# A change to a kernel

A Trainium2 kernel in raw Bass. Each change is traced through the code before it is run; then its result is given, and at the end why.

## The inputs

From the reference program:

~~~python
kernel_name = 'mk_conv_preact_d4_conv_nchw8_r4_9a688d'
~~~

The reference program's inputs, by name, type and shape:

~~~text
x: float32 [32, 8, 64, 64]
L0_conv_K_local: float32 [8, 1, 3, 3]
L0_conv_Wp: float32 [32, 8, 3, 3]
L0_conv_bp: float32 [32]
L0_conv_Wu: float32 [8, 32, 1, 1]
L0_conv_bu: float32 [8]
L0_conv_Wg1: float32 [8, 24, 3, 3]
L0_conv_bg1: float32 [8]
L0_conv_Wg2: float32 [8, 8, 1, 1]
L0_conv_bg2: float32 [8]
L1_conv_weight: float32 [8, 8, 3, 3]
L1_conv_bias: float32 [8]
L2_conv_fc0_w: float32 [4, 10, 4]
L2_conv_fc0_b: float32 [40]
L2_conv_w_w: float32 [4, 4, 10, 10]
L2_conv_w_b: float32 [4, 40]
L2_conv_sp_w1: float32 [4, 4, 10, 10, 12, 12, 2]
L2_conv_sp_w2: float32 [4, 4, 10, 10, 12, 12, 2]
L2_conv_betas: float32 [4, 4]
L2_conv_fc1_w: float32 [4, 32, 10]
L2_conv_fc1_b: float32 [128]
L2_conv_fc2_w: float32 [4, 2, 32]
L2_conv_fc2_b: float32 [8]
L3_conv_weight: float32 [8, 8, 3, 3]
L3_conv_bias: float32 [8]
~~~

## The kernel

This version passes the check below. Parts that the changes do not touch are left out, as marked.

~~~python
import math
from contextlib import ExitStack
import numpy as np
import concourse.bass as bass
from concourse import mybir
F32 = mybir.dt.float32
ALU = mybir.AluOpType
ACT = mybir.ActivationFunctionType
AX = mybir.AxisListType
B, C, H, W = 32, 8, 64, 64
HID = 32
G, SC, WID = 4, 2, 10
M1 = 12
NX = 2 * M1
# ... lines 15 to 17 left out
ROW = B * W
ROWP = B * WP
ROW2 = B * 2 * W
HP = 68
NB = 512
BPB = NB // W
NQ = B // BPB
R1 = 3
WIN1 = 22
R2 = 13
WIN2 = 5
STEPS = 15
LOGI, EPS_C, BETA = 3.9, 0.3, 0.15
FLOOR = -1.0e15
UNITS, S2, B2 = 8, 2, 2
CH = G * WID
# ... lines 34 to 39 stand in the diff
    shift, row = np.zeros((H, 9)), np.zeros((H, 9))
    for h in range(H):
        po = (1.0 / (2 * H) + h * (1.0 - 1.0 / H) / (H - 1)) * math.pi
        sa, ca, sp, cp = math.sin(az), math.cos(az), math.sin(po), math.cos(po)
        for k in range(9):
            xx, yy = (k % 3 - 1) * math.pi / H, (k // 3 - 1) * math.pi / H
            x = sp * sa + ca * xx + cp * sa * yy
            y = -cp + sp * yy
# ... lines 48 to 51 left out
            row[h, k] = round(polar / math.pi * H - 0.5, 9)
# ... lines 53 to 58 left out
def sphere_plan():
    shift, row = sphere_taps()
    plan, masks = [], []
    for runs_in, runs_out in sphere_windows():
# ... lines 63 to 65 left out
        for n, h in enumerate(hs):
            for k in range(9):
                x0, y0 = math.floor(shift[h, k]), math.floor(row[h, k])
                wx, wy = shift[h, k] - x0, row[h, k] - y0
                for dx, fx in ((0, 1 - wx), (1, wx)):
                    for dy, fy in ((0, 1 - wy), (1, wy)):
                        if fx * fy == 0.0:
                            continue
                        y = min(max(y0 + dy, 0), H - 1)
# ... lines 75 to 85 left out
def constants():
# ... lines 87 to 90 left out
    c["gnmask"] = f(((p[:, None] % C) // 2 == (p[None, :] % C) // 2) / (2.0 * H * W))
# ... lines 92 to 110 left out
    w, ky = np.arange(W), np.arange(KY)
    kx = np.concatenate([np.arange(M1), np.arange(H - M1, H)])
    tw = 2 * np.pi * ((ky[:, None] * w[None, :]) % W) / W
    th = 2 * np.pi * ((kx[:, None] * np.arange(H)[None, :]) % H) / H
    a = np.zeros((B2, W, 2, B2, KY))
# ... lines 116 to 118 left out
    c["fw"] = f(a.reshape(PIX, 2 * B2 * KY))
    a = np.zeros((2, 2, H, 2, 2, NX))
# ... lines 121 to 123 left out
    c["fh"] = f(a.transpose(1, 2, 0, 3, 4, 5).reshape(128, 2, 4 * NX))
    c["ih"] = f(np.kron(np.eye(2), np.concatenate([np.cos(th), -np.sin(th)], 0)))
    a = np.zeros((2, B2, KY, B2, W))
    scale = np.where(ky == 0, 1.0, 2.0)[:, None] / (H * W)
    for b in range(B2):
        a[0, b, :, b], a[1, b, :, b] = scale * np.cos(tw), -scale * np.sin(tw)
    c["iw"] = f(a.reshape(2 * B2 * KY, PIX))
    g = np.zeros((3, H, B2, W))
    g[0], g[1], g[2] = np.linspace(0, 1, H)[:, None, None], np.linspace(0, 1, W), 1.0
    c["coords"] = f(g.reshape(3, H * PIX))
# ... lines 134 to 142 left out
    def sb(self, name, shape):
        return self.enter_context(self.nc.sbuf_tensor(f"{self.name}_{name}", shape, F32))
# ... lines 145 to 167 left out
def group_norm(nc, name, src, k, dst_pad=None, dst_plain=None, dst_twice=None, copy=None, nchw=False):
    with Phase(nc, name) as ph:
        T = 4
# ... lines 171 to 174 left out
        part = ph.sb("part", [128, 2, T, B])
        small = ph.sb("small", [128, 6, B])
        zero = ph.sb("zero", [32, ROWP])
        stat = ph.ps("stat", [128, 2, NB])
        loaded = [ph.sem(f"loaded{t}") for t in range(T)]
        mask_in, copied, stored, zeroed = ph.sem("mask_in"), ph.sem("copied"), ph.sem("stored"), ph.sem("zeroed")
        sums, means, centred, squared, sq_sums, variances, rooted, ready, step, twice = (
            ph.sem(n) for n in ("sums", "means", "centred", "squared", "sq_sums", "variances", "rooted", "ready", "step", "twice"))
        def img(ap):
            return ap.rearrange("p (b w) -> p b w", b=B)
# ... lines 185 to 187 left out
        with nc.Block() as block:
            @block.sync
            def _(sp):
# ... lines 191 to 202 left out
                if dst_pad is not None:
                    sp.wait_ge(zeroed, 2)
                    for z in dst_pad:
                        sp.dma_start(z[0], zero[0:C, :]).then_inc(stored, 16)
                        sp.dma_start(z[H + 1:HP].rearrange("h c f -> (h c) f"), zero[0:3 * C, :]).then_inc(stored, 16)
# ... lines 208 to 224 left out
            def _(pe):
                pe.wait_ge(mask_in, 16)
                for q, (come, gone) in enumerate(((sums, means), (sq_sums, variances))):
                    for t in range(T):
                        pe.wait_ge(come, t + 1)
                        mm = nc.tensor.matmul(stat[:, q, 0:B], mask[:, :], part[:, q, t, :], start=t == 0, stop=t == T - 1)
                    mm.then_inc(gone, 1)
# ... lines 232 to 241 left out
            def _(dve):
                if dst_pad is not None:
                    nc.vector.memset(xn[:, :, :], 0.0).then_inc(zeroed, 1)
                    nc.vector.memset(zero[:, :], 0.0).then_inc(zeroed, 1)
                    dve.wait_ge(zeroed, 2)
# ... lines 247 to 252 left out
                for t in range(T):
                    nc.vector.tensor_tensor(img(x[:, t, :]), img(x[:, t, :]), wide(stat[:, 0, 0:B], W, 2), ALU.subtract).then_inc(centred, 1)
# ... lines 255 to 258 left out
                nc.vector.tensor_scalar(small[:, 0, :], stat[:, 1, 0:B], 1e-5, None, ALU.add).then_inc(step, 1)
# ... lines 260 to 273 left out
def coupled_map(nc, k_local, k, xnp, cmp_):
    J = W // 2
    TILES = 2 * C
    with Phase(nc, "cml") as ph:
        line = ph.sb("line", [128, 2, ROW])
        drive = ph.sb("drive", [128, TILES, NB])
        grid = ph.sb("grid", [128, 4, NB])
        logis = ph.sb("logis", [128, TILES, NB])
        moved = ph.sb("moved", [128, TILES, NB])
# ... lines 283 to 289 left out
        acc = ph.ps("acc", [128, 8, NB])
        tables, inc, copied, step, zeroed = (ph.sem(n) for n in ("tables", "inc", "copied", "step", "zeroed"))
# ... lines 292 to 295 left out
        def half(ap, s):
            return ap.rearrange("p (b j s) -> p b j s", b=B, s=2)[:, :, :, s]
        def bj(ap):
            return ap.rearrange("p (b j) -> p b j", j=J)
        with nc.Block() as block:
            @block.sync
            def _(sp):
# ... lines 303 to 306 left out
                for c in range(C):
                    if c >= 2:
                        sp.wait_ge(copied, 2 * (c - 1))
                    for s in range(2):
                        sp.dma_start(line[64 * s:64 * s + 64, c % 2, :].rearrange("p (b w) -> p b w", b=B),
                                     xnp[1:H + 1, c, :].rearrange("h (b w) -> h b w", b=B)[:, :, 1:W + 1]).then_inc(lines[c % 2], 16)
                for c in range(C):
                    sp.wait_ge(spread, 4 * (c + 1))
                    sp.dma_start(cmp_[1:H + 1, c, :], out[:, c % 2, :]).then_inc(stored[c % 2], 16)
# ... lines 316 to 318 left out
            def _(act):
# ... lines 320 to 325 left out
                act.wait_ge(zeroed, 1)
# ... lines 327 to 331 left out
                for t in range(TILES):
# ... lines 333 to 336 left out
                    o = out[:, c % 2, :].rearrange("p (b w) -> p b w", b=B)[:, 16 * (t % 2):16 * (t % 2) + 16, 1:W + 1].rearrange("p b (j s) -> p b j s", s=2)
# ... lines 338 to 340 left out
            def _(dve):
                nc.vector.memset(moved[:, :, :], 0.0).then_inc(zeroed, 1)
# ... lines 343 to 402 left out
def nca(nc, wp, bp, wu, bu, k, xnp, ncp):
    K, MH, MO = 3 * (R1 + 2) * C, R1 * HID, R1 * C
    with Phase(nc, "nca") as ph:
        win = ph.sb("win", [K, 2, ROWP])
        hid = ph.sb("hid", [MH, 2, NB])
        out = ph.sb("out", [MO, 2, ROWP])
        wfull = ph.sb("wfull", [K, HID, 9])
        wmat = ph.sb("wmat", [K, R1, HID])
# ... lines 411 to 417 left out
        conv = ph.ps("conv", [MH, 4, NB])
        point = ph.ps("point", [MO, 4, NB])
        tables, step, mats_ready, zeroed = (ph.sem(n) for n in ("tables", "step", "mats_ready", "zeroed"))
# ... lines 421 to 423 left out
        with nc.Block() as block:
            @block.sync
            def _(sp):
# ... lines 427 to 443 left out
                sp.wait_ge(zeroed, 1)
# ... lines 445 to 453 left out
                sp.dma_start(ncp[H + 1:HP].rearrange("h c f -> (h c) f"), zero[:, :]).then_inc(border, 16)
                sp.wait_ge(border, 16)
            @block.vector
            def _(dve):
# ... lines 458 to 460 left out
                nc.vector.tensor_copy(zero[:, 0:1], zero[:, 0:1]).then_inc(zeroed, 1)
                dve.wait_ge(tables, 16 * 26)
                n = build_rows(nc, dve, tmp[:, :, :], wmat[:, :, :], wfull[:, :, :], mask1[:, :, :], step, 2)
# ... lines 464 to 466 left out
            def _(pe):
# ... lines 468 to 473 left out
                with pe.Fori(0, WIN1 // 2) as i:
                    for s in range(2):
                        pe.wait_ge(loaded[s], i * 48 + 48)
                        for q in range(NQ):
                            n = s * NQ + q
                            pe.wait_ge(hid_ready, i * QW + max(0, n - 3))
                            rhs = win[:, s, :].rearrange("p (b w) -> p b w", b=B)[:, q * BPB:(q + 1) * BPB, 0:W]
                            nc.tensor.matmul(conv[:, n % 4, :], wmat[:, :, :].rearrange("p h o -> p (h o)"), rhs, start=True, stop=True).then_inc(conv_done, 1)
# ... lines 482 to 485 left out
            def _(act):
                def sigmoid(i, n):
# ... lines 488 to 491 left out
                    o = out[:, s, :].rearrange("p (b w) -> p b w", b=B)[:, q * BPB:(q + 1) * BPB, 1:W + 1]
                    nc.scalar.activation(o, point[:, n % 4, :].rearrange("p (b w) -> p b w", w=W), ACT.Sigmoid, bias=buc[:, :]).then_inc(out_ready, 1)
# ... lines 494 to 502 left out
def gate(nc, wg1, bg1, wg2, bg2, k, xnp, cmp_, ncp, x0, x1):
    K, M = (R2 + 2) * C, R2 * C
    with Phase(nc, "gate") as ph:
        win = ph.sb("win", [K, 3, ROWP])
        mid = ph.sb("mid", [M, 3, ROW])
        hid = ph.sb("hid", [M, 2, NB])
        g = ph.sb("g", [M, 2, NB])
        prod = ph.sb("prod", [M, 2, NB])
        out = ph.sb("out", [M, ROW])
        wsrc = ph.sb("wsrc", [K, C, 27])
        wmat = ph.sb("wmat", [K, 9, R2, C])
# ... lines 514 to 519 left out
        conv = ph.ps("conv", [M, 4, NB])
        point = ph.ps("point", [M, 4, NB])
# ... lines 522 to 525 left out
        with nc.Block() as block:
            @block.sync
            def _(sp):
# ... lines 529 to 538 left out
                for v in range(WIN2):
                    r = v * R2
                    n = min(R2, H - r)
# ... lines 542 to 545 left out
                    if v:
                        m = min(R2, H - r + R2)
                        sp.dma_start(x1[r - R2:r].rearrange("h c f -> (h c) f"), out[:, :]).then_inc(stored, 16)
                    for i, t in enumerate((cmp_, ncp)):
                        sp.dma_start(mid[:, i, :].rearrange("p (b w) -> p b w", b=B),
                                     t[r + 1:r + 1 + R2].rearrange("h c (b w) -> (h c) b w", b=B)[:, :, 1:W + 1]).then_inc(mids, 16)
# ... lines 552 to 556 left out
                sp.dma_start(x1[r:H].rearrange("h c f -> (h c) f"), out[0:(H - r) * C, :]).then_inc(stored, 16)
# ... lines 558 to 565 left out
            def _(dve):
# ... lines 567 to 570 left out
                for src in range(3):
                    for kx in range(3):
                        n = build_rows(nc, dve, tmp[:, :, :], wmat[:, 3 * src + kx], wsrc[:, :, 9 * src + kx:9 * src + kx + 7:3], mask2[:, :, :], step, n)
                build_rows(nc, dve, None, w2mat[:, :, :], w2src[:, :, :], maskr[:, :, :], step, n)
                nc.vector.tensor_copy(w2mat[:, 0, 0:1], w2mat[:, 0, 0:1]).then_inc(mats_ready, 1)
                for v in range(WIN2):
                    dve.wait_ge(diff_ready, 2 * (v + 1))
                    for q in range(NQ):
                        n = v * NQ + q
                        cols = slice(q * NB, (q + 1) * NB)
                        dve.wait_ge(g_ready, n + 1)
                        nc.vector.tensor_tensor(prod[:, n % 2, :], g[:, n % 2, :], mid[:, 0, cols], ALU.mult).then_inc(scaled, 1)
# ... lines 583 to 585 left out
                        nc.vector.tensor_tensor(out[:, cols], prod[:, n % 2, :], mid[:, 2, cols], ALU.add).then_inc(out_ready, 1)
            @block.tensor
            def _(pe):
# ... lines 589 to 595 left out
                for v in range(WIN2):
                    pe.wait_ge(loaded, 48 * (v + 1))
                    for q in range(NQ):
# ... lines 599 to 601 left out
                        for src in range(3):
                            rows = win[:, src, :].rearrange("p (b w) -> p b w", b=B)
                            for kx in range(3):
                                mm = nc.tensor.matmul(conv[:, n % 4, :], wmat[:, 3 * src + kx].rearrange("p h o -> p (h o)"),
                                                      rows[:, q * BPB:(q + 1) * BPB, kx:kx + W],
                                                      start=src == 0 and kx == 0, stop=src == 2 and kx == 2)
                        mm.then_inc(conv_done, 1)
# ... lines 609 to 612 left out
            def _(act):
                act.wait_ge(mats_ready, 1)
                def sigmoid(n):
# ... lines 616 to 618 left out
                    nc.scalar.activation(g[:, n % 2, :], point[:, n % 4, :], ACT.Sigmoid, bias=b2c[:, :]).then_inc(g_ready, 1)
# ... lines 620 to 627 left out
def sphere_conv(nc, name, weight, bias, k, xn2, xin, xout, nchw=False):
# ... lines 629 to 632 left out
    with Phase(nc, name) as ph:
# ... lines 634 to 640 left out
        acc = ph.ps("acc", [104, 8, NB])
# ... lines 642 to 644 left out
        with nc.Block() as block:
            @block.sync
            def _(sp):
# ... lines 648 to 652 left out
                def store(v):
                    p = 0
                    for a, b in plan[v][1]:
                        src = res[p:p + (b - a) * C, v % 2, :]
                        if nchw:
                            for c in range(C):
                                sp.dma_start(xout[:, c, a:b, :].rearrange("b h w -> h b w"),
                                             res[p + c:p + (b - a) * C:C, v % 2, :].rearrange("p (b w) -> p b w", b=B)).then_inc(stored[v % 2], 16)
# ... lines 661 to 665 left out
                for v in range(wins):
# ... lines 667 to 669 left out
                    for a, b in plan[v][0]:
                        sp.dma_start(win[p:p + (b - a) * C, v % 2, :], xn2[a:b].rearrange("h c f -> (h c) f")).then_inc(loaded[v % 2], 16)
# ... lines 672 to 686 left out
            def _(dve):
# ... lines 688 to 703 left out
                for v, (_, outs, _) in enumerate(plan):
                    m = sum(b - a for a, b in outs) * C
                    dve.wait_ge(res_in[v % 2], 16 * sum(len(plan[u][1]) for u in range(v % 2, v + 1, 2)))
                    for q in range(NQ):
                        dve.wait_ge(acc_done, n + 1)
                        r = res[0:m, v % 2, q * NB:(q + 1) * NB]
# ... lines 710 to 713 left out
            def _(pe):
                n, at = 0, 0
                for v, (ins, outs, ps) in enumerate(plan):
# ... lines 717 to 719 left out
                    rows = win[:, v % 2, :].rearrange("p (b w) -> p b w", b=B)
                    for q in range(NQ):
                        if n >= 8:
                            pe.wait_ge(out_ready, n - 7)
                        for j, (d, _) in enumerate(ps):
                            mm = nc.tensor.matmul(acc[0:m, n % 8, :], mats[:, at + j].rearrange("p h o -> p (h o)")[:, 0:m],
                                                  rows[:, q * BPB:(q + 1) * BPB, d:d + W], start=j == 0, stop=j == len(ps) - 1)
                        mm.then_inc(acc_done, 1)
# ... lines 728 to 737 left out
        nc.vector.tensor_tensor(work[:, 4], work[:, 5], work[:, 3], ALU.add).then_inc(step, 1)
    else:
        act.wait_ge(step, 3)
        nc.scalar.activation(work[:, 1], work[:, 2], ACT.Exp).then_inc(step, 1)
        act.wait_ge(step, 4)
        nc.scalar.activation(work[:, 5], work[:, 1], ACT.Ln, bias=1.0).then_inc(step, 1)
        act.wait_ge(step, 6)
def spectral_layer(nc, layer, a, k, xn2, src, dst, mixed, modes, x2, x3):
# ... lines 746 to 762 stand in the diff
            hsig, hact = ph.sb("hsig", [128, 2, NB]), ph.sb("hact", [128, 2, NB])
            res = ph.sb("res", [16, H * PIX])
# ... lines 765 to 771 stand in the diff
        if swish:
            sig = ph.sb("sig", [128, 2, 4 * CS])
        if swish or last:
            beta = ph.sb("beta", [128, 6, G])
        pj, pz, pt, pw = (ph.ps(n, [128, 2, NB]) for n in ("pj", "pz", "pt", "pw"))
        tables, set_up, step = ph.sem("tables"), ph.sem("set_up"), ph.sem("step")
        chan_in, coef_in = [ph.sem("chan_in0"), ph.sem("chan_in1")], [ph.sem("coef_in0"), ph.sem("coef_in1")]
        both_out = [ph.sem("both_out0"), ph.sem("both_out1")]
        (j_done, z_done, t_done, w_done, h_done, j_out, sig_out, b_out, ta_out, td_out, c_out, d_out, m_out, turned_out,
         f_done, f_sig, f_act, p_done, p_out, res_in, res_out) = (ph.sem(n) for n in (
             "j_done", "z_done", "t_done", "w_done", "h_done", "j_out", "sig_out", "b_out", "ta_out", "td_out", "c_out", "d_out",
             "m_out", "turned_out", "f_done", "f_sig", "f_act", "p_done", "p_out", "res_in", "res_out"))
        n_tables = [0]
        with nc.Block() as block:
            @block.sync
            def _(sp):
# ... lines 788 to 796 stand in the diff
                            table(wv[s * C + 2 * g:s * C + 2 * g + 2, g, s, :], a["L2_conv_fc0_w"][g, :, 0:SC].rearrange("o i -> i o"))
                            table(wv[2 * C:2 * C + 2, g, s, :], a["L2_conv_fc0_w"][g, :, SC:SC + 2].rearrange("o i -> i o"))
                        else:
                            p = (g * S2 + s) * WID
                            table(wv[p:p + WID, g, s, :], a["L2_conv_w_w"][layer - 1, g].rearrange("o i -> i o"))
                for s in range(S2):
                    if first:
                        table(wv[2 * C + 2:2 * C + 3, :, s, :], a["L2_conv_fc0_b"].rearrange("(a g o) -> a g o", a=1, g=G))
                        table(chan[2 * C:KA, s, :], k["coords"])
                    else:
# ... lines 807 to 815 stand in the diff
                if last:
                    for g in range(G):
                        table(beta[32 * g:32 * g + 32, 0, 0:1], a["L2_conv_betas"][LAYERS - 1, g:g + 1].partition_broadcast(32))
                        for s in range(S2):
                            p = (g * S2 + s) * WID
                            table(f1[p:p + WID, s, FC * g:FC * g + FC], a["L2_conv_fc1_w"][g].rearrange("o i -> i o"))
                            table(f2[FC * g:FC * g + FC, s, s * C + 2 * g:s * C + 2 * g + 2], a["L2_conv_fc2_w"][g].rearrange("t o -> o t"))
                    for s in range(S2):
                        table(f1[CS:CS + 1, s, :], a["L2_conv_fc1_b"].rearrange("(a f) -> a f", a=1))
                        table(bcol[s * C:s * C + C, :], a["L2_conv_fc2_b"].rearrange("(f a) -> f a", a=1))
                CHAN_DMAS = S2 if first else 1
                def load_chan(u, s):
                    if first:
                        for t in range(S2):
                            sp.dma_start(chan[t * C:t * C + C, s, :].rearrange("p (h f) -> p h f", h=H),
                                         xn2[:, :, bass.ds(u * 4 * W + t * PIX, PIX)].rearrange("h c f -> c h f")).then_inc(chan_in[s], 16)
                    else:
                        sp.dma_start(chan[0:CS, s, :], src[bass.ds(u, 1)].rearrange("a p f -> (a p) f")).then_inc(chan_in[s], 16)
                def load_coef(u, s):
                    for half in range(2):
                        sp.dma_start(coef[2 * NX * half:2 * NX * (half + 1), s % ISL, :, :],
                                     mixed[:, :, half * 20:half * 20 + 20, bass.ds(u * 2 * SB, 2 * SB)].rearrange("r x c f -> (r x) c f")
                                     ).then_inc(coef_in[s % ISL], 16)
                def unit(i, s, more):
                    u = i * 2 + s
                    if last:
                        sp.wait_ge(res_out, u * 32)
                        for t in range(S2):
                            sp.dma_start(res[t * C:t * C + C, :].rearrange("p (h f) -> p h f", h=H),
                                         x2[:, :, bass.ds(u * 4 * W + t * PIX, PIX)].rearrange("h c f -> c h f")).then_inc(res_in, 16)
                    if not first and (more or (last and s == 0)):
                        sp.wait_ge(j_done, u * NJ + NJ)
                        load_coef(u + ISL, s + ISL)
                    if more:
                        sp.wait_ge(z_done, u * NZ + NZ)
                        load_chan(u + 2, s)
                    if last:
                        sp.wait_ge(p_out, u * NZ + NZ)
                        for t in range(S2):
                            sp.dma_start(x3[:, :, bass.ds(u * 4 * W + t * PIX, PIX)].rearrange("h c f -> c h f"),
                                         res[t * C:t * C + C, :].rearrange("p (h f) -> p h f", h=H)).then_inc(res_out, 16)
                        return
                    for q in range(4):
# ... lines 859 to 861 left out
                        sp.dma_start(dst[bass.ds(u, 1)].rearrange("a p f -> (a p) f")[:, f], turned[:, f]).then_inc(turned_out, 16)
                    sp.wait_ge(d_out, u * NH + NH)
                    sp.wait_ge(m_out, u * NH + NH)
                    at = bass.ds(u * SB, SB)
                    for i2 in range(2):
                        r = slice(48 * i2, 48 * i2 + 48)
                        sp.dma_start(modes[1:3, :, i2:CH:2, at].rearrange("k x c f -> (k x) c f"),
                                     both[r, s, :].rearrange("p (c f) -> p c f", f=SB)).then_inc(both_out[s], 16)
                        r = slice(48 * i2 + NX, 48 * i2 + 48)
                        sp.dma_start(modes[0, :, i2:CH:2, at],
                                     minus[r, s, :].rearrange("p (c f) -> p c f", f=SB)).then_inc(both_out[s], 16)
                for s in range(2):
                    load_chan(s, s)
                    if not first and s < ISL:
                        load_coef(s, s)
                with sp.Fori(0, UNITS // 2 - 1) as i:
                    for s in range(2):
                        unit(i, s, True)
                for s in range(2):
                    unit(UNITS // 2 - 1, s, False)
                if last:
                    sp.wait_ge(res_out, UNITS * 32)
                else:
                    sp.wait_ge(turned_out, UNITS * 64)
                    for s in range(2):
                        sp.wait_ge(both_out[s], UNITS * 32)
# ... lines 888 to 893 stand in the diff
                        pe.wait_ge(coef_in[s], (u - s) * 16 + 32)
                    else:
                        pe.wait_ge(coef_in[0], u * 32 + 32)
                    for t in range(NJ):
                        pe.wait_ge(j_out, u * NJ + max(0, t - 1))
                        if last and t == 0:
                            pe.wait_ge(p_out, u * NZ)
                        for n in range(4):
                            cs = 4 * t + n
                            g, sub, i = cs // 20, cs // 10 % 2, cs % 10
                            mm = nc.tensor.matmul(pj[0:SB, t % 2, n * 2 * H:(n + 1) * 2 * H],
                                                  coef[:, s % ISL, g * WID + i, sub * SB:(sub + 1) * SB],
                                                  ih[:, :], start=n == 0, stop=True, skip_group_check=True)
                        mm.then_inc(j_done, 1)
                def pointwise(u, s, t):
                    if t == 0:
                        pe.wait_ge(chan_in[s], (u - s) * 8 * chan_dmas + 16 * chan_dmas)
# ... lines 911 to 923 stand in the diff
                    pe.wait_ge(td_out if t % 2 else ta_out, u * 8 + t // 2)
                    for n in range(4):
                        mm = nc.tensor.transpose(pt[0:CS, t % 2, n * PIX:(n + 1) * PIX], act_b[:, :, 4 * t + n], ident[:, :])
                    mm.then_inc(t_done, 1)
                def forward(u):
                    for t in range(NW):
                        if t < 2:
# ... lines 931 to 952 stand in the diff
                    for s in range(2):
                        pe.wait_ge(f_act, u * 2 * NZ + 2 * t + s + 1)
                        mm = nc.tensor.matmul(pj[0:16, t % 2, :], f2[:, s, :], hact[:, s, :], start=s == 0, stop=s == 1)
                    mm.then_inc(p_done, 1)
                with pe.Fori(0, UNITS // 2) as i:
                    for s in range(2):
                        u = i * 2 + s
                        if not first:
                            inverse_rows(u, s)
                        for t in range(NZ + 2):
                            if t < NZ:
# ... lines 964 to 966 left out
                            if last and t >= 4:
                                head(u, t - 4)
                                if t >= 5:
                                    head_out(u, t - 5)
                        if last:
                            for t in range(NZ - 2, NZ):
                                head(u, t)
                                head_out(u, t - 1)
                            head_out(u, NZ - 1)
                        else:
# ... lines 977 to 982 stand in the diff
                    softplus(nc, None, act, beta[:, :, 0:1], tables, 16 * n_tables[0], step, "scalar")
                def cols_out(u, t):
# ... lines 985 to 998 stand in the diff
                    if t == 0:
                        act.wait_ge(*((f_done, u * 2 * NZ) if last else (turned_out, u * 64)))
                    nc.scalar.activation(turned[0:CS, t * NB:(t + 1) * NB], pt[0:CS, 0, :], ACT.Copy).then_inc(ta_out, 1)
                def head_sigmoid(u, t):
                    for s in range(2):
                        act.wait_ge(f_done, u * 2 * NZ + 2 * t + s + 1)
                        act.wait_ge(f_act, u * 2 * NZ + max(0, 2 * t + s - 1))
                        nc.scalar.activation(hsig[:, s, :], pw[:, s, :], ACT.Sigmoid, scale=beta[:, 4, 0:1]).then_inc(f_sig, 1)
                with act.Fori(0, UNITS // 2) as i:
                    for s in range(2):
                        u = i * 2 + s
                        if not first:
                            for t in range(NJ):
                                cols_out(u, t)
                        for t in range(NZ + 2):
                            if t < NZ and swish:
# ... lines 1015 to 1017 left out
                            if last and t >= 4:
                                head_sigmoid(u, t - 4)
                        if last:
                            head_sigmoid(u, NZ - 2)
                            head_sigmoid(u, NZ - 1)
                        else:
                            act.wait_ge(both_out[s], i * 64)
                            for t in range(NH):
                                act.wait_ge(d_out, u * NH + t + 1)
                                f = slice(t * 480, t * 480 + 480)
# ... lines 1028 to 1040 stand in the diff
                    softplus(nc, dve, None, beta[:, :, 0:1], tables, 16 * n_tables[0], step, "vector")
# ... lines 1042 to 1048 stand in the diff
                        nc.vector.scalar_tensor_tensor(out=o, in0=z, scalar=1.0 / 1.1, in1=sig[:, t % 2, :].rearrange("p (h c) -> p h c", c=CS),
                                                       op0=ALU.mult, op1=ALU.mult).then_inc(b_out, 1)
                    else:
                        dve.wait_ge(z_done, u * NZ + t + 1)
                        nc.vector.tensor_copy(o, z).then_inc(b_out, 1)
                def turned_odd(u, t):
                    dve.wait_ge(t_done, u * NZ + t + 1)
                    if t == 1:
                        dve.wait_ge(*((f_done, u * 2 * NZ) if last else (turned_out, u * 64)))
                    nc.vector.tensor_copy(turned[0:CS, t * NB:(t + 1) * NB], pt[0:CS, 1, :]).then_inc(td_out, 1)
                def column_spectra(u, t):
# ... lines 1060 to 1070 stand in the diff
                        dve.wait_ge(p_done, u * NZ + t)
                        nc.vector.scalar_tensor_tensor(out=hact[:, s, :], in0=pw[:, s, :], scalar=1.0 / 1.1, in1=hsig[:, s, :],
                                                       op0=ALU.mult, op1=ALU.mult).then_inc(f_act, 1)
                def head_res(u, t):
                    if t == 0:
                        dve.wait_ge(res_in, u * 32 + 32)
                    dve.wait_ge(p_done, u * NZ + t + 1)
                    r = res[:, t * NB:(t + 1) * NB]
                    nc.vector.scalar_tensor_tensor(out=r, in0=pj[0:16, t % 2, :], scalar=bcol[:, :], in1=r,
                                                   op0=ALU.add, op1=ALU.add).then_inc(p_out, 1)
                with dve.Fori(0, UNITS // 2) as i:
                    for s in range(2):
                        u = i * 2 + s
                        for t in range(NZ + 2):
                            if t < NZ:
# ... lines 1086 to 1088 left out
                            if last and t >= 4:
# ... lines 1090 to 1092 left out
                        if last:
                            for t in range(NZ - 2, NZ):
                                head_act(u, t)
                                head_res(u, t - 1)
                            head_res(u, NZ - 1)
                        else:
                            for t in range(NW):
                                column_spectra(u, t)
                            for t in range(NH):
                                dve.wait_ge(h_done, u * NH + t + 1)
# ... lines 1103 to 1117 stand in the diff
        w_in, x_in, stored = ([ph.sem(f"{n}{s}") for s in range(2)] for n in ("w_in", "x_in", "stored"))
        HT = TILES // 2
        PARTS = ((0, 0, 0, 1.0), (0, 1, 1, 1.0), (1, 0, 1, 1.0), (1, 1, 0, -1.0))
        def tile(s, t, ri, v, part):
            z = acc[:, t % 4, 0:384].rearrange("p (y r a c) -> p y r a c", y=6, r=2, c=B2)[:, :, part]
            o = om[:, s, t // 2, ri, :].rearrange("p (a v c y) -> p y a v c", v=2, c=B2, y=KY)[:, 6 * (t % 2):6 * (t % 2) + 6, :, v]
            return o, z
# ... lines 1125 to 1131 stand in the diff
                    for ri in range(2):
                        sp.dma_start(mixed[ri, XC * n:XC * n + XC].rearrange("x c f -> c x f"), om[:, n % 2, :, ri, :]).then_inc(stored[n % 2], 16)
                for n in range(CHUNKS):
                    s = n % 2
                    if n >= 2:
                        sp.wait_ge(done, (n - 1) * TILES)
                    w = (w1 if n < CHUNKS // 2 else w2)[layer].rearrange("g i o x y r -> g i o (x y r)")
                    at = (n % (CHUNKS // 2)) * XC * F
                    for g in range(G):
                        sp.dma_start(wt[g * WID:(g + 1) * WID, s, g, :, :], w[g, :, :, at:at + XC * F]).then_inc(w_in[s], 16)
                        sp.dma_start(wt[CH + g * WID:CH + (g + 1) * WID, s, g, :, 0:XC * F - 1], w[g, :, :, at + 1:at + XC * F]).then_inc(w_in[s], 16)
                    for half, kind in ((0, 1), (1, 0)):
                        for ri in range(2):
                            sp.dma_start(xm[half * CH:half * CH + CH, s, :, ri, :],
                                         modes[kind + ri, XC * n:XC * n + XC].rearrange("x c f -> c x f")).then_inc(x_in[s], 16)
                    if n:
                        store(n - 1)
                store(CHUNKS - 1)
                for s in range(2):
                    sp.wait_ge(stored[s], 16 * 2 * (CHUNKS // 2))
# ... lines 1152 to 1157 stand in the diff
                        dve.wait_ge(stored[s], i * 32)
                        for t in range(0, TILES, 2):
                            dve.wait_ge(done, n * TILES + t + 1)
                            for ri, v, part, sign in PARTS:
                                o, z = tile(s, t, ri, v, part)
                                if sign > 0:
                                    nc.vector.tensor_copy(o, z)
                                else:
                                    nc.vector.tensor_scalar(o, z, -1.0, None, ALU.mult).then_inc(out_v, 1)
            @block.scalar
            def _(act):
                with act.Fori(0, CHUNKS // 2) as i:
                    for s in range(2):
                        n = i * 2 + s
                        act.wait_ge(stored[s], i * 32)
                        for t in range(1, TILES, 2):
                            act.wait_ge(done, n * TILES + t + 1)
                            for ri, v, part, sign in PARTS:
                                o, z = tile(s, t, ri, v, part)
                                op = nc.scalar.activation(o, z, ACT.Copy, scale=sign)
                            op.then_inc(out_s, 1)
            @block.tensor
            def _(pe):
                with pe.Fori(0, CHUNKS // 2) as i:
                    for s in range(2):
# ... lines 1183 to 1185 left out
                        for t in range(TILES):
                            x, half = t // 2, t % 2
                            pe.wait_ge(out_s if half else out_v, n * HT + max(0, t // 2 - 1))
                            rows = xm[:, s, x, :, :].rearrange("p r (b y) -> p r b y", y=KY)
                            for m in range(6):
                                y = 6 * half + m
                                mm = nc.tensor.matmul(acc[:, t % 4, m * 64:(m + 1) * 64], wt[:, s, :, :, x * F + 2 * y],
                                                      rows[:, :, :, y], start=m == 0, stop=True, skip_group_check=True)
                            mm.then_inc(done, 1)
def spectral(nc, a, k, xn2, form, modes, mixed, x2, x3):
    for layer in range(LAYERS + 1):
        spectral_layer(nc, layer, a, k, xn2, form[(layer + 1) % 2], form[layer % 2], mixed, modes, x2, x3)
        if layer < LAYERS:
            mix_modes(nc, layer, a["L2_conv_sp_w1"], a["L2_conv_sp_w2"], modes, mixed)
INS = ['x', 'L0_conv_K_local', 'L0_conv_Wp', 'L0_conv_bp', 'L0_conv_Wu', 'L0_conv_bu', 'L0_conv_Wg1', 'L0_conv_bg1',
       'L0_conv_Wg2', 'L0_conv_bg2', 'L1_conv_weight', 'L1_conv_bias', 'L2_conv_fc0_w', 'L2_conv_fc0_b', 'L2_conv_w_w',
       'L2_conv_w_b', 'L2_conv_sp_w1', 'L2_conv_sp_w2', 'L2_conv_betas', 'L2_conv_fc1_w', 'L2_conv_fc1_b',
       'L2_conv_fc2_w', 'L2_conv_fc2_b', 'L3_conv_weight', 'L3_conv_bias']
SCRATCH = {
    "xnp": [HP, C, ROWP], "cmp": [HP, C, ROWP], "ncp": [HP, C, ROWP],
    "x0": [H, C, ROW], "x1": [H, C, ROW], "x2": [H, C, ROW], "x3": [H, C, ROW],
    "xt1": [H, C, ROW2], "xt3": [H, C, ROW2], "xn2": [H, C, ROW],
    "form": [2, UNITS, CS, H * PIX],
    "modes": [3, NX, CH, B * KY],
    "mixed": [2, NX, CH, 2 * B * KY],
}
def program(nc, a, k, s, out):
    group_norm(nc, "gn0", a["x"], k, dst_pad=[s["xnp"], s["cmp"], s["ncp"]], copy=s["x0"], nchw=True)
    coupled_map(nc, a["L0_conv_K_local"], k, s["xnp"], s["cmp"])
    nca(nc, a["L0_conv_Wp"], a["L0_conv_bp"], a["L0_conv_Wu"], a["L0_conv_bu"], k, s["xnp"], s["ncp"])
    gate(nc, a["L0_conv_Wg1"], a["L0_conv_bg1"], a["L0_conv_Wg2"], a["L0_conv_bg2"], k, s["xnp"], s["cmp"], s["ncp"], s["x0"], s["x1"])
    group_norm(nc, "gn1", s["x1"], k, dst_twice=s["xt1"])
    sphere_conv(nc, "sph1", a["L1_conv_weight"], a["L1_conv_bias"], k, s["xt1"], s["x1"], s["x2"])
    group_norm(nc, "gn2", s["x2"], k, dst_plain=s["xn2"])
    spectral(nc, a, k, s["xn2"], s["form"], s["modes"], s["mixed"], s["x2"], s["x3"])
    group_norm(nc, "gn3", s["x3"], k, dst_twice=s["xt3"])
    sphere_conv(nc, "sph3", a["L3_conv_weight"], a["L3_conv_bias"], k, s["xt3"], s["x3"], out, nchw=True)
def kernel(**inputs):
# ... lines 1224 to 1227 left out
    for name in INS:
        v = np.ascontiguousarray(inputs[name])
        arrays[f"in_{name}"] = v
        a[name] = nc.dram_tensor(f"in_{name}", v.shape, mybir.dt.from_np(v.dtype), kind="ExternalInput").ap()
    for name, v in constants().items():
        arrays[f"const_{name}"] = v
        k[name] = nc.dram_tensor(f"const_{name}", v.shape, F32, kind="ExternalInput").ap()
    s = {name: nc.dram_tensor(f"scratch_{name}", shape, F32, kind="Internal").ap() for name, shape in SCRATCH.items()}
    out = nc.dram_tensor("out", [B, C, H, W], F32, kind="ExternalOutput").ap()
    program(nc, a, k, s, out)
    r = _run(nc, [arrays], core_ids=[0])
    return r.results[0]["out"]
~~~

## The check

Each version is built for the chip and then run in the instruction-level simulator with its race detector on. The run must end, and the outputs must be finite and agree with the reference within bounds. A version can fail by a data race, a semaphore race, a deadlock, NaN or inf, wrong values, a read of memory that it has not written, or a refusal by the build. The simulator fills memory that was never written with NaN and refuses most reads of bytes that still belong to an earlier tile.

## Change 1, to the kernel above

~~~diff
--- before.py
+++ after.py
@@ -34,6 +34,7 @@
 CS = CH * S2
 PIX = B2 * W
 KY = M1
+KP, ZP = 96, 128
 SB = S2 * B2 * KY
 def sphere_taps():
     az = (-1.0 + 1.0 / W) * math.pi
@@ -746,17 +747,18 @@
     first, last = layer == 0, layer == LAYERS
     swish = 1 <= layer < LAYERS
     KA = 2 * C + 3 if first else CS + 1
-    NJ, NZ, NW, NH = CS // 8, H // 4, 5, 2
+    NJ, NZ, NW, NH = CS // 8, H // 4, G * S2, 2
     ISL = 1 if last else 2
+    ZEROS = 3 if first else 7 if last else 5
     with Phase(nc, f"spec{layer}") as ph:
         chan = ph.sb("chan", [96, 2, H * PIX])
-        wmat = ph.sb("wmat", [96, CS])
+        wmat = ph.sb("wmat", [KP, ZP])
         ident = ph.sb("ident", [128, 128])
         act_b = ph.sb("act", [128, CS, H])
         if not first:
             coef = ph.sb("coef", [4 * NX, ISL, CH // 2, 2 * SB])
-            cols = ph.sb("cols", [SB, H, CS])
-            ih, iw = ph.sb("ih", [4 * NX, 2 * H]), ph.sb("iw", [SB, PIX])
+            cols = ph.sb("cols", [KP, H, CS])
+            ih, iw = ph.sb("ih", [4 * NX, 2 * H]), ph.sb("iw", [KP, PIX])
         if last:
             turned = ph.sb("turned", [96, H * PIX])
             f1, f2 = ph.sb("f1", [96, 2, 128]), ph.sb("f2", [128, 2, 16])
@@ -765,7 +767,7 @@
             bcol = ph.sb("bcol", [16, 1])
         else:
             turned = ph.sb("turned", [CS, H * PIX])
-            fw, fh = ph.sb("fw", [128, SB]), ph.sb("fh", [128, 2, 4 * NX])
+            fw, fh = ph.sb("fw", [128, 2 * SB]), ph.sb("fh", [128, 2, 4 * NX])
             wfreq = ph.sb("wfreq", [128, 2, 20 * SB])
             both = ph.sb("both", [4 * NX, 2, 20 * SB])
             minus = ph.sb("minus", [4 * NX, 2, 20 * SB])
@@ -788,9 +790,9 @@
                 def table(dst_, src_):
                     sp.dma_start(dst_, src_, allow_slow_non_contiguous=True).then_inc(tables, 16)
                     n_tables[0] += 1
-                sp.wait_ge(set_up, 2 + 2 * last)
+                sp.wait_ge(set_up, ZEROS)
                 table(ident[:, :], k["ident"])
-                wv = wmat[:, :].rearrange("p (g s o) -> p g s o", g=G, s=S2)
+                wv = wmat[:, 0:CS].rearrange("p (g s o) -> p g s o", g=G, s=S2)
                 for g in range(G):
                     for s in range(S2):
                         if first:
@@ -807,9 +809,9 @@
                         table(wv[CS:CS + 1, :, s, :], a["L2_conv_w_b"][layer - 1:layer].rearrange("a (g o) -> a g o", g=G))
                 if not first:
                     table(ih[:, :], k["ih"])
-                    table(iw[:, :], k["iw"])
+                    table(iw[0:SB, :], k["iw"])
                 if not last:
-                    table(fw[:, :], k["fw"])
+                    table(fw[:, 0:SB], k["fw"])
                     table(fh[:, :, :], k["fh"])
                 if swish:
                     table(beta[:, 0, :], a["L2_conv_betas"][layer - 1].partition_broadcast(128))
@@ -888,6 +890,7 @@
             chan_dmas = S2 if first else 1
             @block.tensor
             def _(pe):
+                pe.wait_ge(set_up, ZEROS)
                 pe.wait_ge(tables, 16 * n_tables[0])
                 def inverse_rows(u, s):
                     if ISL == 2:
@@ -911,13 +914,13 @@
                         if not first:
                             pe.wait_ge(j_out, u * NJ + NJ)
                     pe.wait_ge(b_out, u * NZ + max(0, t - 1))
-                    if not first:
-                        nc.tensor.matmul(pz[:, t % 2, 0:4 * CS], iw[:, :], cols[:, 4 * t:4 * t + 4, :].rearrange("p h c -> p (h c)"),
-                                         start=True, stop=False, skip_group_check=True)
                     for n in range(4):
                         h = 4 * t + n
-                        mm = nc.tensor.matmul(pz[:, t % 2, n * CS:(n + 1) * CS], chan[0:KA, s, h * PIX:(h + 1) * PIX], wmat[0:KA, :],
-                                              start=first and n == 0, stop=n == 3, skip_group_check=True)
+                        mm = nc.tensor.matmul(pz[:, t % 2, n * ZP:(n + 1) * ZP], chan[:, s, h * PIX:(h + 1) * PIX], wmat[:, :],
+                                              start=n == 0, stop=first and n == 3, skip_group_check=True)
+                    if not first:
+                        mm = nc.tensor.matmul(pz[:, t % 2, :].rearrange("p (h c) -> p h c", c=ZP)[:, :, 0:CS], iw[:, :],
+                                              cols[:, 4 * t:4 * t + 4, :], start=False, stop=True, skip_group_check=True)
                     mm.then_inc(z_done, 1)
                 def turn(u, t):
                     pe.wait_ge(b_out, u * NZ + t + 1)
@@ -931,22 +934,22 @@
                             pe.wait_ge(d_out, u * NH)
                         else:
                             pe.wait_ge(c_out, u * NW + t - 1)
-                        for n in range(8):
-                            c0 = n * WID + 2 * t
-                            mm = nc.tensor.matmul(pw[:, t % 2, n * SB:(n + 1) * SB], act_b[:, c0:c0 + 2, :].rearrange("p c h -> p (c h)"),
+                        for n in range(5):
+                            c0 = t * WID + 2 * n
+                            mm = nc.tensor.matmul(pw[:, t % 2, n * 2 * SB:(n + 1) * 2 * SB], act_b[:, c0:c0 + 2, :].rearrange("p c h -> p (c h)"),
                                                   fw[:, :], start=n == 0, stop=True, skip_group_check=True)
                         mm.then_inc(w_done, 1)
                     pe.wait_ge(c_out, u * NW + NW)
                     for t in range(NH):
                         for ri in range(2):
-                            mm = nc.tensor.matmul(pw[0:4 * NX, 1 - t, 0:480], fh[:, ri, :], wfreq[:, ri, t * 480:t * 480 + 480],
+                            mm = nc.tensor.matmul(pw[0:4 * NX, t, 0:480], fh[:, ri, :], wfreq[:, ri, t * 480:t * 480 + 480],
                                                   start=ri == 0, stop=ri == 1)
                         mm.then_inc(h_done, 1)
                 def head(u, t):
                     pe.wait_ge(td_out if t % 2 else ta_out, u * 8 + t // 2 + 1)
                     for s in range(2):
                         pe.wait_ge(f_act, u * 2 * NZ + max(0, 2 * t + s - 1))
-                        nc.tensor.matmul(pw[:, s, :], f1[0:CS + 1, s, :], turned[0:CS + 1, t * NB:(t + 1) * NB],
+                        nc.tensor.matmul(pw[:, s, :], f1[:, s, :], turned[:, t * NB:(t + 1) * NB],
                                          start=True, stop=True).then_inc(f_done, 1)
                 def head_out(u, t):
                     pe.wait_ge(p_out, u * NZ + max(0, t - 1))
@@ -977,6 +980,8 @@
                             forward(u)
             @block.scalar
             def _(act):
+                if not first:
+                    act.wait_ge(set_up, ZEROS)
                 if swish:
                     softplus(nc, None, act, beta[:, :, :], tables, 16 * n_tables[0], step, "scalar")
                 if last:
@@ -985,14 +990,14 @@
                     act.wait_ge(j_done, u * NJ + t + 1)
                     if t == 0:
                         act.wait_ge(z_done, u * NZ)
-                    nc.scalar.activation(cols[:, :, :].rearrange("p h (a c) -> p c a h", a=2)[:, 4 * t:4 * t + 4],
+                    nc.scalar.activation(cols[0:SB, :, :].rearrange("p h (a c) -> p c a h", a=2)[:, 4 * t:4 * t + 4],
                                          pj[0:SB, t % 2, :].rearrange("p (c a h) -> p c a h", a=2, h=H), ACT.Copy).then_inc(j_out, 1)
                 def sigmoid(u, t):
                     act.wait_ge(z_done, u * NZ + t + 1)
                     act.wait_ge(b_out, u * NZ + max(0, t - 1))
                     for g in range(G):
                         f = lambda ap: ap.rearrange("p (h g c) -> p h g c", h=4, g=G)[:, :, g, :]
-                        op = nc.scalar.activation(f(sig[:, t % 2, :]), f(pz[:, t % 2, 0:4 * CS]), ACT.Sigmoid, scale=beta[:, 4, g:g + 1])
+                        op = nc.scalar.activation(f(sig[:, t % 2, :]), pz[:, t % 2, :].rearrange("p (h c) -> p h c", c=ZP)[:, :, 20 * g:20 * g + 20], ACT.Sigmoid, scale=beta[:, 4, g:g + 1])
                     op.then_inc(sig_out, 1)
                 def turned_even(u, t):
                     act.wait_ge(t_done, u * NZ + t + 1)
@@ -1028,13 +1033,20 @@
                                 nc.scalar.activation(minus[:, s, f], both[:, s, f], ACT.Copy, scale=-1.0).then_inc(m_out, 1)
             @block.vector
             def _(dve):
-                nc.vector.memset(chan[64:96, :, :], 1.0).then_inc(set_up, 1)
                 nc.vector.memset(wmat[:, :], 0.0).then_inc(set_up, 1)
+                if first:
+                    nc.vector.memset(chan[:, :, :], 0.0).then_inc(set_up, 1)
+                else:
+                    nc.vector.memset(chan[64:KP, :, :], 1.0).then_inc(set_up, 1)
+                    nc.vector.memset(iw[:, :], 0.0).then_inc(set_up, 1)
+                    nc.vector.memset(cols[:, :, :], 0.0).then_inc(set_up, 1)
+                if not last:
+                    nc.vector.memset(fw[:, :], 0.0).then_inc(set_up, 1)
                 if last:
                     nc.vector.memset(f1[:, :, :], 0.0).then_inc(set_up, 1)
                     nc.vector.memset(f2[:, :, :], 0.0).then_inc(set_up, 1)
-                    nc.vector.memset(turned[64:96, :], 1.0).then_inc(set_up, 1)
-                    dve.wait_ge(set_up, 5)
+                    nc.vector.memset(turned[64:KP, :], 1.0).then_inc(set_up, 1)
+                dve.wait_ge(set_up, ZEROS)
                 if swish:
                     softplus(nc, dve, None, beta[:, :, :], tables, 16 * n_tables[0], step, "vector")
                 if last:
@@ -1042,7 +1054,7 @@
                 def activate(u, t):
                     if t == 0:
                         dve.wait_ge(*((t_done, u * NZ) if last else (w_done, u * NW)))
-                    z = pz[:, t % 2, 0:4 * CS].rearrange("p (h c) -> p h c", c=CS)
+                    z = pz[:, t % 2, :].rearrange("p (h c) -> p h c", c=ZP)[:, :, 0:CS]
                     o = act_b[:, :, 4 * t:4 * t + 4].rearrange("p c h -> p h c")
                     if swish:
                         dve.wait_ge(sig_out, u * NZ + t + 1)
@@ -1060,11 +1072,9 @@
                     dve.wait_ge(w_done, u * NW + t + 1)
                     if t == 0:
                         dve.wait_ge(h_done, u * NH)
-                    for ri in range(2):
-                        o = wfreq[:, ri, :].rearrange("p (g i s f) -> p g i s f", g=G, i=5, s=S2)[:, :, t]
-                        z = pw[:, t % 2, 0:8 * SB].rearrange("p (g s r f) -> p g s r f", g=G, s=S2, r=2)[:, :, :, ri]
-                        op = nc.vector.tensor_copy(o, z)
-                    op.then_inc(c_out, 1)
+                    o = wfreq[:, :, :].rearrange("p r (g i s f) -> p g s i r f", g=G, i=5, s=S2)[:, t // S2, t % S2]
+                    z = pw[:, t % 2, 0:10 * SB].rearrange("p (i r f) -> p i r f", i=5, r=4)[:, :, 0:2]
+                    nc.vector.tensor_copy(o, z).then_inc(c_out, 1)
                 def head_act(u, t):
                     for s in range(2):
                         dve.wait_ge(f_sig, u * 2 * NZ + 2 * t + s + 1)
@@ -1103,15 +1113,15 @@
                                 if t == 0:
                                     dve.wait_ge(both_out[s], i * 64)
                                     dve.wait_ge(m_out, u * NH)
-                                nc.vector.tensor_copy(both[:, s, t * 480:t * 480 + 480], pw[0:4 * NX, 1 - t, 0:480]).then_inc(d_out, 1)
+                                nc.vector.tensor_copy(both[:, s, t * 480:t * 480 + 480], pw[0:4 * NX, t, 0:480]).then_inc(d_out, 1)
 def mix_modes(nc, layer, w1, w2, modes, mixed):
     XC = 6
     CHUNKS = NX // XC
     TILES = 2 * XC
     F = 2 * KY
     with Phase(nc, f"mix{layer}") as ph:
-        wt = ph.sb("wt", [2 * CH, 2, G, WID, XC * F])
-        xm = ph.sb("xm", [2 * CH, 2, XC, 2, B * KY])
+        wt = ph.sb("wt", [KP, 2, G, WID, XC * F])
+        xm = ph.sb("xm", [KP, 2, XC, 2, B * KY])
         om = ph.sb("om", [CH, 2, XC, 2, 2 * B * KY])
         acc = ph.ps("acc", [CH, 4, NB])
         zeroed, done, out_v, out_s = (ph.sem(n) for n in ("zeroed", "done", "out_v", "out_s"))
@@ -1125,7 +1135,7 @@
         with nc.Block() as block:
             @block.sync
             def _(sp):
-                sp.wait_ge(zeroed, 1)
+                sp.wait_ge(zeroed, 2)
                 def store(n):
                     sp.wait_ge(out_v, (n + 1) * HT)
                     sp.wait_ge(out_s, (n + 1) * HT)
@@ -1152,6 +1162,7 @@
             @block.vector
             def _(dve):
                 nc.vector.memset(wt[:, :, :, :, :], 0.0).then_inc(zeroed, 1)
+                nc.vector.memset(xm[64:KP, :, :, :, :], 0.0).then_inc(zeroed, 1)
                 with dve.Fori(0, CHUNKS // 2) as i:
                     for s in range(2):
                         n = i * 2 + s
~~~

### Trace

1. Hunks in order.
- Constants: `KP, ZP = 96, 128`; `SB` stays 2·2·12 = 48, `CS` = 80, `PIX` = 128.
- Sizes: `NW` goes from 5 to `G * S2` = 8; `ZEROS` is 3, 5 or 7; `wmat` becomes [96,128]; `cols` and `iw` get 96 partitions; `fw` gets 96 columns.
- Sync tables: wait on `set_up` for `ZEROS`; `wv` on `wmat[:, 0:CS]`; `iw[0:SB, :]`; `fw[:, 0:SB]`.
- PE: new `set_up` wait; `pz` written at pitch 128, `chan` products first and `iw` last; `forward` regrouped; h bank `1 - t` becomes `t`; head uses 96 rows.
- ACT: new `set_up` wait, `cols[0:SB]`, new `pz` view.
- DVE: memsets, `pz` view, `column_spectra`, bank `t`.
- `mix_modes`: `wt` and `xm` on 96 partitions, `zeroed` reaches 2.

2. Do the counts of `set_up` match? First layer: `wmat`, `chan`, `fw` give 3. Middle: `wmat`, `chan`, `iw`, `cols`, `fw` give 5. Last: `wmat`, `chan`, `iw`, `cols`, `f1`, `f2`, `turned` give 7. All increments are on the vector queue, and each wait shown asks for the full total, so no wait waits for a memset that is absent.

3. Who writes every row the wider `chan` matmul reads? First layer: `memset(chan[:, :, :], 0.0)` covers 96 rows, then DMAs replace 0–15 and 16–18. Other layers: DMA fills 0–79 and the memset of `chan[64:KP]` puts ones in 80–95. `wmat` is zeroed over 96×128 before tables land, so rows past `KA` multiply by zero; row 80 carries the bias. The table DMAs and `load_chan` follow `sp.wait_ge(set_up, ZEROS)` in program order, so the memset of rows 64–79 precedes the load. PE waits for `set_up`, `tables` and `chan_in`. The reads are of finite, ordered bytes.

4. `pz` addressing: n = 0..3 at n·128, ending at 512 fp32, is exactly one 2 KiB bank. The first product has `start=n == 0`, M = 128, so all four quadrants' bits of the bank are cleared; n = 1, 2, 3 find clear bits and overwrite. By the Trainium skill's PSUM page, a matmul without the first flag adds where the bit is set. The `iw` product writes `[:, :, 0:CS]`, 4×80, columns just set by the four products, so it adds. Its rhs `cols[:, 4*t:4*t+4, :]` is also 96×4×80, N = 320. Does a missing stop on the earlier products matter? Where the `iw` product runs, the group's last one has `stop=True` and covers every column that is read; the same page finds that flag without effect.

5. `iw` contraction over 96: `iw` rows 48–95 and `cols` rows 48–95 come from the memsets. ACT writes `cols[0:SB]`; could that precede the DVE memset and be wiped? `if not first: act.wait_ge(set_up, ZEROS)` stands at the head of the ACT block, which closes it. The `iw` table DMA follows the sync wait.

6. Reuse of `cols` and `pz`: `z_done` is now attached to the `iw` matmul, the last reader of `cols` and later than every `chan` read. The tensor page says MATMULs complete in order, so `act.wait_ge(z_done, u * NZ)` and sync's wait before `load_chan` still cover both. Bank t%2 at t = 2 waits `b_out` ≥ u·16+1, the release of t = 0; at t = 15, u·16+14, that is t = 13. In swish layers `b_out` follows `sig_out`, hence ACT's read too.

7. Views of `pz`: ACT takes columns 20g..20g+19 in four rows of pitch 128, [128,4,20], into the same shape in `sig`. DVE reads [128,4,80] against `o` [p,h,c]. Old column h·80+c and new h·128+c name the same element.

8. `forward`: channel index is (g·2+s)·10+i. New t is (g,s), n the pair: t = 0 takes 0–9, t = 3 takes 30–39, t = 7 ends at 79. Output n·96..n·96+95 ends at 480, inside a bank; columns 48–95 of each come from zeroed `fw`. Each block is 4 groups of 24, of which the first two are r = 0, 1.
`z` is therefore [p,5,2,24]. `o` from `(g i s f)` with f = 960/40 = 24, indexed `[t // S2, t % S2]`, is [p,5,2,24] with steps 48, 960, 1. Eight trips write 8·240 = 1920 = 2·960 elements, all of `wfreq`. Three free dims per operand, one PSUM input; nothing is illegal there.

9. `pw` waits: t = 0, 1 need `d_out` ≥ u·2, the previous unit's reads of both h banks. t = 2 needs `c_out` ≥ u·8+1 (bank 0's t = 0 read); t = 7 needs u·8+6, meaning t = 5. Does bank `t` for h collide with a late column read? `pe.wait_ge(c_out, u * NW + NW)` requires all eight. The reader uses `pw[0:4 * NX, t, 0:480]`, same bank. `wfreq` is rewritten only after `h_done` ≥ u·2, and `act_b` after `w_done` ≥ u·8; both sides use the new `NW`, so no count is stale and no cycle forms.

10. Head: `turned` rows 64–95 are set to 1 by DVE, then ACT and DVE write 0–79. ACT is ordered by its `set_up` wait, DVE by `dve.wait_ge(set_up, ZEROS)`. Row 80 stays one for the bias in `f1[CS]`; `f1` rows 81–95 are zero.

11. `mix_modes`: `wt` is zeroed on 96 rows, `xm[64:KP]` zeroed, and sync waits `zeroed` ≥ 2 before any DMA to rows 64–79. Rows 80–95 reach PE through memset, sync wait, DMA, then its input waits (lines left out). The unloaded off-diagonal blocks of `wt` are read along that same chain. Padding adds 0·0.

12. Space: per-partition growth is 192 bytes each for `wmat` and `fw`; extra partitions cost no bytes per partition.

13. Weighing: no fault survived. The riskiest access is the strided accumulating `iw` product into `pz`, closed by `start=n == 0` over the full bank with all its columns written first; next is ACT's write to `cols`, closed by its `set_up` wait. The forecast is a pass.

Verdict before the run: it passes the check (chance of passing: 88 in 100).

### Result

The version passed the check.

## Why change 1 passed

A near version was refused by the build:

~~~text
AssertionError: activation partition size mismatch: AP[0] has 96 partitions, AP[1] has 48 partitions
  line 1254, in program: spectral_layer(nc, 1, a, k, s["xn2"], s["form"][0], nc.dram_tensor("f2x",[UNITS, CS, H * PIX],F32,kind="Internal").ap(), s["mixed"], s["modes"], s["x2"], s["x3"])
  line 981, in spectral_layer: @block.scalar
  line 1017, in _: cols_out(u, t)
  line 993, in cols_out: nc.scalar.activation(cols[:, :, :].rearrange("p h (a c) -> p c a h", a=2)[:, 4 * t:4 * t + 4],
~~~

From that version to this one:

~~~diff
--- before.py
+++ after.py
@@ -991,5 +991,5 @@
                     if t == 0:
                         act.wait_ge(z_done, u * NZ)
-                    nc.scalar.activation(cols[:, :, :].rearrange("p h (a c) -> p c a h", a=2)[:, 4 * t:4 * t + 4],
+                    nc.scalar.activation(cols[0:SB, :, :].rearrange("p h (a c) -> p c a h", a=2)[:, 4 * t:4 * t + 4],
                                          pj[0:SB, t % 2, :].rearrange("p (c a h) -> p c a h", a=2, h=H), ACT.Copy).then_inc(j_out, 1)
                 def sigmoid(u, t):
@@ -1040,5 +1040,5 @@
                     nc.vector.memset(chan[64:KP, :, :], 1.0).then_inc(set_up, 1)
                     nc.vector.memset(iw[:, :], 0.0).then_inc(set_up, 1)
-                    nc.vector.memset(cols[32:KP, :, :], 0.0).then_inc(set_up, 1)
+                    nc.vector.memset(cols[:, :, :], 0.0).then_inc(set_up, 1)
                 if not last:
                     nc.vector.memset(fw[:, :], 0.0).then_inc(set_up, 1)
@@ -1249,7 +1249,2 @@
     r = _run(nc, [arrays], core_ids=[0])
     return r.results[0]["out"]
-def program(nc, a, k, s, out):
-    spectral_layer(nc, 0, a, k, s["xn2"], s["form"][1], s["form"][0], s["mixed"], s["modes"], s["x2"], s["x3"])
-    mix_modes(nc, 0, a["L2_conv_sp_w1"], a["L2_conv_sp_w2"], s["modes"], s["mixed"])
-    spectral_layer(nc, 1, a, k, s["xn2"], s["form"][0], nc.dram_tensor("f2x",[UNITS, CS, H * PIX],F32,kind="Internal").ap(), s["mixed"], s["modes"], s["x2"], s["x3"])
-    spectral(nc, a, k, s["xn2"], s["form"], s["modes"], s["mixed"], s["x2"], s["x3"])
~~~

The place that could most easily break is the widening of `cols` from `SB` = 48 to `KP` = 96 partitions. PE now reads all 96 as the moving operand against `iw[:, :]`, while the drain from `pj[0:SB, t % 2, :]` still produces 48. The line that keeps it legal is `nc.scalar.activation(cols[0:SB, :, :]...`.

The near version had `cols[:, :, :]` there, and the builder refused it: "AP[0] has 96 partitions, AP[1] has 48 partitions". The deciding rule, that an activation's output and input must have the same partition count, comes from the message.

Rows 48 to 95 of `cols` therefore depend on the memset. In this version `memset(cols[:, :, :], 0.0)` writes them, and `act.wait_ge(set_up, ZEROS)` keeps it ahead of ACT's writes. The near version zeroed `cols[32:KP, :, :]`; the message does not concern that line, and its effect is not run.

The accumulation in `pz` also holds. The product with `start=n == 0` clears the bank's bits, four products write all 512 columns, and the `iw` product adds onto 320 of them, by the has_written rule of the Trainium skill's PSUM page.

On a chip. No chip run of this version is shown, and a pass in the simulator leaves that open.

The trace in hindsight. The forecast was right. Steps 4, 5 and 8 carried it: the `pz` accumulation, the `cols` ordering and the regrouped spectra. Recounted: `ZEROS` 3, 5, 7; `pz` 4·128 = 512; spectra 8·240 = 1920 = 2·960; `c_out` at t = 7 is u·8+6; `wmat` and `fw` each grow 48·4 = 192 bytes.

One gap: step 5 quotes "ACT writes `cols[0:SB]`" and tests only its order against the memset. It does not set 48 output partitions against the 48 of `pj[0:SB]`, the point on which the near version was refused.

Step 11 partly rests on PE input waits left out. The pass settles for the simulator the missing stop on the `chan` products and the strided `iw` output.

To carry over. When a tile is padded to more partitions for a matmul, check each engine write into it for a partition count equal to its source's, and check that a memset ordered before those writes fills the padding rows.
